# A change to a kernel

A Trainium2 kernel in Tile. Each change is traced through the code before it is run; then its result is given, and at the end why.

## The inputs

From the reference program:

~~~python
kernel_name = 'mk_conv_seq_d2_conv_nhwc96_6575f0'
~~~

The reference program's inputs, by name, type and shape:

~~~text
x: float32 [4, 128, 96, 96]
L0_conv_g_w: float32 [64, 128]
L0_conv_g_b: float32 [64]
L0_conv_theta_w: float32 [64, 128]
L0_conv_theta_b: float32 [64]
L0_conv_phi_w: float32 [64, 128]
L0_conv_phi_b: float32 [64]
L0_conv_W_w: float32 [128, 64]
L0_conv_W_b: float32 [128]
L0_conv_bn_gamma: float32 [128]
L0_conv_bn_beta: float32 [128]
L0_conv_bn_mean: float32 [128]
L0_conv_bn_var: float32 [128]
L1_conv_g_w: float32 [64, 128]
L1_conv_g_b: float32 [64]
L1_conv_theta_w: float32 [64, 128]
L1_conv_theta_b: float32 [64]
L1_conv_phi_w: float32 [64, 128]
L1_conv_phi_b: float32 [64]
L1_conv_W_w: float32 [128, 64]
L1_conv_W_b: float32 [128]
L1_conv_bn_gamma: float32 [128]
L1_conv_bn_beta: float32 [128]
L1_conv_bn_mean: float32 [128]
L1_conv_bn_var: float32 [128]
~~~

## The kernel

This version passes the check below. Parts that the changes do not touch are left out, as marked.

~~~python
from contextlib import ExitStack
import concourse.bass as bass
import concourse.tile as tile
from concourse import mybir
from concourse.bass import ts
from concourse.masks import make_identity
from concourse._compat import with_exitstack
F32 = mybir.dt.float32
I32 = mybir.dt.int32
AF = mybir.ActivationFunctionType
ALU = mybir.AluOpType
AX = mybir.AxisListType
PSUM = bass.MemoryType.PSUM
P = 128
B, C, CI, H, W = 4, 128, 64, 96, 96
HW = H * W
NK = (H // 2) * (W // 2)
QT = 512
NQ = HW // QT
KT = 128
NKT = NK // KT
GT = 6
CC = 4 * W
MC = 384
NMC = NK // MC
BN_EPS = 1e-5
PARAMS = ["g_w", "g_b", "theta_w", "theta_b", "phi_w", "phi_b", "W_w", "W_b",
          "bn_gamma", "bn_beta", "bn_mean", "bn_var"]
PT = 2 * QT
NP = HW // PT
KB = 2
NB = NKT // KB
FIRST = 7
NU = 4
UB = 3
UN = 4 * W
UK = UN // 4
TB = NKT // 2
STEPS = (8, 9, 11, 12, 14, 17, 20, 23)
THETAS = 6
ALONE = (1, 10)
LOADS = (4, 12)
STORE = 3
DRAIN = 15
FOLDS = (8, 9, 11, 12, 15), (17, 18, 20, 21, 24)
HALVES = (11, 1)
SOON = 8
NORM, PROJECT = (1, 11), (3, 13)
PREPARE = (1, 4, 10)
SQ = 32
EXPS = 5
WARM = (6, 3)
CYCLE = 2 * NB
ORDER = ((0, 0), (1, 0), (0, 1), (2, 0), (1, 1), (3, 0), (2, 1), (3, 1))
SHIFT = 35.0
SUM_MIN, SUM_MAX = 1e-20, 1e30
@with_exitstack
def shifted_blocks(ctx: ExitStack, tc: tile.TileContext, x: bass.AP, layers, out: bass.AP, flag):
    nc = tc.nc
    const = ctx.enter_context(tc.tile_pool(name="const", bufs=1))
    prep = ctx.enter_context(tc.tile_pool(name="prep", bufs=1))
    xp = ctx.enter_context(tc.tile_pool(name="xp", bufs=3))
    kvp = ctx.enter_context(tc.tile_pool(name="kvp", bufs=2))
    work = ctx.enter_context(tc.tile_pool(name="work", bufs=2))
    rowp = ctx.enter_context(
        tc.tile_pool(name="rowp", bufs=2, space=bass.MemoryType.DRAM)
    )
    ps_sc = ctx.enter_context(tc.tile_pool(name="ps_sc", bufs=2, space=PSUM))
    ps_av = ctx.enter_context(tc.tile_pool(name="ps_av", bufs=1, space=PSUM))
    ps_misc = ctx.enter_context(tc.tile_pool(name="ps_misc", bufs=2, space=PSUM))
    engines = {mybir.EngineType.PE, mybir.EngineType.DVE, mybir.EngineType.Activation,
               mybir.EngineType.SP, mybir.EngineType.Pool}
    ctx.enter_context(tc.manual_schedule(engines=engines))
    kept = const.tile([P, UN], F32, name="kept")
    ident, first_rows, late_rows = (kept[:, ts(i, P)] for i in range(3))
    make_identity(nc, ident)
    eps = const.tile([P, 1], F32, name="eps")
    nc.vector.memset(eps, BN_EPS)
    nshift = const.tile([P, 1], F32, name="nshift")
    nc.vector.memset(nshift, -SHIFT)
    ones = const.tile([P, CI], F32, name="ones")
    nc.vector.memset(ones, 1.0)
    notes = const.tile([P, len(ORDER) * NP + 1, 2], F32, name="notes")
    nc.vector.memset(notes, 0.0)
    stage = const.tile([P, NK], F32, name="stage")
    pooled = const.tile([P, 2, UB * UK], F32, name="pooled")
    sums = [const.tile([P, 2, UN], F32, name=f"sums_{i}") for i in range(2)]
    parts = const.tile([P, SQ], F32, name="parts")
    nc.vector.memset(parts, 1.0)
    limits = const.tile([P, 2], F32, name="limits")
    for i, limit in enumerate((SUM_MAX, 1.0 / SUM_MIN)):
        nc.vector.memset(limits[:, i : i + 1], limit)
    def new_x(b):
        return xp.tile([C, HW], F32, tag="x", name=f"x_{b}")
    def load_part(b, xt, i, n):
        src = x[b].rearrange("c h w -> c (h w)")
        nc.sync.dma_start(out=xt[:, ts(i, HW // n)], in_=src[:, ts(i, HW // n)])
    def load_x(b, n=6):
        xt = new_x(b)
        for i in range(n):
            load_part(b, xt, i, n)
        return xt
    def as_row(src):
        return src.rearrange("(o c) -> o c", o=1)
    def transposed(src, rows, cols, name, ps=None):
        if ps is None:
            ps = ps_misc.tile([P, QT], F32, tag="misc", name=f"{name}_ps")
        nc.tensor.transpose(ps[:cols, :rows], src, ident[:rows, :rows])
        t = const.tile([cols, rows], F32, name=name)
        nc.vector.tensor_copy(t, ps[:cols, :rows])
        return t
    def turned(dst, src):
        squares = [(i, j) for i in range(src.shape[0] // SQ) for j in range(src.shape[1] // SQ)]
        def step(some):
            for i, j in some:
                nc.vector.transpose(dst[ts(j, SQ), ts(i, SQ)], src[ts(i, SQ), ts(j, SQ)])
        return [lambda n=n: step(squares[n : n + 4]) for n in range(0, len(squares), 4)]
    class Layer:
        def __init__(self, l, p):
            self.l, self.p, self.col = l, p, {}
        def load_gphi(self, engines):
            self.gphi_nat = prep.tile([2 * CI, C], F32, tag="gphi_nat", name=f"gphi_nat_{self.l}")
            for i, key in enumerate(("g", "phi")):
                engines[i].dma_start(out=self.gphi_nat[ts(i, CI), :], in_=self.p[f"{key}_w"])
        def load_theta(self, engine):
            self.theta_nat = prep.tile([CI, C], F32, tag="theta_nat", name=f"theta_nat_{self.l}")
            engine.dma_start(out=self.theta_nat, in_=self.p["theta_w"])
        def load_W(self, engine):
            self.W_nat = prep.tile([C, CI], F32, tag="W_nat", name=f"W_nat_{self.l}")
            engine.dma_start(out=self.W_nat, in_=self.p["W_w"])
            self.g_b = prep.tile([C, CI], F32, tag="g_b", name=f"g_b_{self.l}")
            engine.dma_start(out=self.g_b, in_=self.p["g_b"].partition_broadcast(C))
        def make_std(self):
            self.std = prep.tile([C, 1], F32, name=f"std_{self.l}")
            nc.scalar.activation(self.std, self.col["bn_var"], AF.Sqrt, bias=eps)
        def make_gphi(self):
            self.gphi = transposed(self.gphi_nat, 2 * CI, C, f"gphiT_{self.l}")
        def make_theta(self, ps=None):
            self.theta = transposed(self.theta_nat, CI, C, f"thetaT_{self.l}", ps=ps)
        def make_scale(self):
            nc.vector.reciprocal(self.inv, self.std)
            nc.vector.tensor_mul(self.inv, self.inv, self.col["bn_gamma"])
            nc.vector.tensor_scalar(self.W_bn, self.W_nat, self.inv, None, ALU.mult)
        def steps_gphi(self):
            self.gphi = const.tile([C, 2 * CI], F32, name=f"gphiT_{self.l}")
            return turned(self.gphi, self.gphi_nat)
        def steps_mixed(self):
            low, high = slice(0, CI), slice(CI, P)
            g, phi = slice(0, CI), slice(CI, 2 * CI)
            m = self.mixed = const.tile([P, 7, CI], F32, name=f"mixed_{self.l}")
            w, theta = self.gphi, self.theta
            sub, add = nc.vector.tensor_sub, nc.vector.tensor_add
            def crossed():
                nc.scalar.copy(m[low, 3, :], theta[high])
                nc.scalar.copy(m[high, 1:3, :], w[low].rearrange("p (i c) -> p i c", i=2))
                nc.scalar.copy(m[high, 5, :], theta[low])
            def lower():
                sub(m[low, 1, :], w[low, g], w[low, phi])
                sub(m[low, 2, :], w[low, g], m[low, 3, :])
                sub(m[low, 4, :], w[low, g], theta[low])
                sub(m[low, 6, :], m[low, 1, :], theta[low])
                add(m[low, 5, :], m[low, 6, :], m[low, 3, :])
                sub(m[high, 0, :], w[high, g], m[high, 1, :])
            def upper():
                for i in (1, 2):
                    sub(m[high, i, :], m[high, i, :], w[high, phi])
                sub(m[high, 3, :], w[high, g], w[high, phi])
                sub(m[high, 4, :], w[high, g], theta[high])
                sub(m[high, 5, :], m[high, 5, :], theta[high])
            def crossed_again():
                nc.scalar.copy(m[high, 6, :], m[low, 6, :])
                nc.scalar.copy(m[low, 0, :], m[high, 0, :])
            def last():
                add(m[high, 6, :], m[high, 6, :], w[high, phi])
            return [crossed, lower, upper, crossed_again, last]
        def steps_theta(self):
            self.theta = const.tile([C, CI], F32, name=f"thetaT_{self.l}")
            return turned(self.theta, self.theta_nat)
        def steps_W(self):
            self.W = const.tile([2 * CI, C], F32, name=f"WT_{self.l}")
            self.W_bn = prep.tile([C, CI], F32, tag="W_bn", name=f"W_bn_{self.l}")
            self.inv = prep.tile([C, 1], F32, name=f"inv_{self.l}")
            twice = lambda: nc.scalar.copy(self.W[CI:, :], self.W[:CI, :])
            return [self.make_scale] + turned(self.W[:CI, :], self.W_bn) + [twice, self.make_shift]
        def make_shift(self):
            nc.vector.tensor_mul(self.g_b, self.g_b, self.W_bn)
            through = prep.tile([C, 1], F32, name=f"through_{self.l}")
            nc.vector.tensor_reduce(through, self.g_b, AX.X, ALU.add)
            shift = const.tile([C, 1], F32, name=f"shift_{self.l}")
            nc.vector.tensor_sub(shift, self.col["W_b"], self.col["bn_mean"])
            nc.vector.scalar_tensor_tensor(
                shift, shift, self.inv, self.col["bn_beta"], op0=ALU.mult, op1=ALU.add
            )
            nc.vector.tensor_add(shift, shift, through)
            self.shift = shift
    def columns(wanted, name, engine, rows=None):
        rows_given = rows
        if rows is None:
            rows = prep.tile([SQ, C], F32, name=f"rows_{name}")
        nc.vector.memset(rows, 0.0)
        for i, (w, key) in enumerate(wanted):
            n = w.p[key].shape[0]
            if n < C and rows_given is None:
                engine.dma_start(
                    out=rows[i : i + 1, :].rearrange("o (h n) -> o h n", n=n),
                    in_=as_row(w.p[key]).unsqueeze(1).to_broadcast([1, C // n, n]),
                )
                continue
            for h in range(C // n):
                engine.dma_start(out=rows[i : i + 1, ts(h, n)], in_=as_row(w.p[key]))
        def make(between=None):
            cols = const.tile([C, SQ if between is None else len(wanted)], F32, name=f"cols_{name}")
            for step in turned(cols if between is None else between, rows):
                step()
            if between is not None:
                nc.vector.tensor_copy(cols, between[:, : len(wanted)])
            for i, (w, key) in enumerate(wanted):
                w.col[key] = cols[:, i : i + 1]
        return make
    def two_banks(name):
        return [ps_misc.tile([P, QT], F32, tag="misc", name=f"{name}_{i}") for i in range(2)]
    def crosswise(part, take):
        def half(step):
            for c in range(2):
                for i in range(2):
                    out, lhsT, rhs = part(i, ts(i ^ step, CI), c)
                    nc.tensor.matmul(out, lhsT=lhsT, rhs=rhs, start=step == 0, stop=step == 1)
        return (lambda: half(0)), (lambda: half(1)), take
    class Block:
        def __init__(self, xt, w, store, name):
            self.xt, self.w, self.store, self.name = xt, w, store, name
            self.whole, self.gphi = False, stage
        def begin_keys(self):
            name = self.name
            self.phi = kvp.tile([P, NK], F32, tag="phi", name=f"phi_{name}")
            self.gT = kvp.tile([P, NKT, CI], F32, tag="gT", name=f"gT_{name}")
            self.centre = kvp.tile([P, 1], F32, tag="centre", name=f"centre_{name}")
            if not self.whole:
                self.thetas = rowp.tile([P, HW // 2], F32, tag="thetas", name=f"thetas_{name}")
        def keys_of(self, k, c, h):
            if self.whole:
                return self.phi[ts(h, CI), ts(2 * k + c, CI)]
            plane = h if k < TB else 1 - h
            return self.planes()[ts(h, CI), plane, ts(2 * (k % TB) + c, CI)]
        def planes(self):
            return self.phi.rearrange("p (i n) -> p i n", i=2)
        def chunk(self, k, rows):
            first, height, left, width = ((0, 8, 0, 64), (8, 8, 0, 64), (0, 16, 64, 32))[k % 3]
            first += k // 3 * 16
            pixels = self.xt[rows, :].rearrange("p (h w) -> p h w", w=W)
            return pixels[:, first : first + height, left : left + width]
        def pool(self, k, ps):
            w = self.chunk(k, slice(0, CI)).shape[2] // 2
            nc.vector.tensor_reduce(
                self.gphi[:, ts(k, KT)].rearrange("p (h w) -> p h w", w=w),
                ps.rearrange("p (h a w b) -> p h w a b", a=2, b=2, w=w),
                AX.XY,
                ALU.max,
            )
        def products(self, k, ps, upper=True, lower=True):
            pixels = self.chunk(k, slice(0, P))
            n = pixels.shape[1] // 2
            some = slice(0 if upper else n, 2 * n if lower else n)
            cols = slice(0 if upper else QT // 2, QT if lower else QT // 2)
            for c in range(2):
                nc.tensor.matmul(
                    ps[ts(c, CI), cols], lhsT=self.w.gphi[:, ts(c, CI)],
                    rhs=pixels[:, some, :], start=True, stop=True,
                )
        def banks(self, j):
            if j % 2 == 0:
                return two_banks(f"gphi_ps_{self.name}_{j}")
            ps = ps_sc.tile([P, PT], F32, tag="sc", name=f"gphi_ps_{self.name}_{j}")
            return [ps[:, ts(i, QT)] for i in range(2)]
        def pooled(self, j):
            pss = self.banks(j)
            for step in (self.products, self.pool):
                for i in range(2):
                    step(j * KB + i, pss[i])
        def pooled_first(self):
            pss = self.banks(0) + self.banks(1)
            self.products(0, pss[0])
            self.products(2, pss[2], lower=False)
            self.pool(0, pss[0])
            self.products(1, pss[1])
            self.pool(1, pss[1])
            self.products(2, pss[2], upper=False)
            self.products(3, pss[3])
            return pss[2:]
        def chunks(self, j):
            pss = two_banks(f"gphi_ps_{self.name}_{j}")
            def part(i, rows, c):
                return (
                    pss[i][ts(c, CI), :], self.w.gphi[rows, ts(c, CI)],
                    self.chunk(j * KB + i, rows),
                )
            def take():
                for i in range(2):
                    self.pool(j * KB + i, pss[i])
            return crosswise(part, take)
        def centring(self, n):
            centre, gphi = self.centre, self.gphi
            nc.vector.tensor_reduce(centre[CI:, :], gphi[CI:, : n * KT], AX.X, ALU.add)
            nc.vector.tensor_scalar(
                centre[CI:, :], centre[CI:, :], -1.0 / (n * KT), None, ALU.mult
            )
        def centred(self, keys):
            nc.scalar.activation(
                self.phi[CI:, keys], self.gphi[CI:, keys], AF.Identity, bias=self.centre[CI:, :]
            )
        def copied(self, keys):
            nc.scalar.copy(self.phi[:CI, keys], self.phi[CI:, keys])
        def batch(self, j):
            self.centred(ts(j, KB * KT))
            self.copied(ts(j, KB * KT))
        def square(self, i, k):
            tiles = ts(i, GT)
            g = self.gphi[:CI, :].rearrange("p (t k) -> p t k", k=KT)
            for c in range(CI // 32):
                nc.vector.transpose(
                    self.gT[ts(k, 32), tiles, ts(c, 32)], g[ts(c, 32), tiles, ts(k, 32)]
                )
    class Unit:
        def __init__(self, blk, u):
            self.blk, self.u, self.name = blk, u, f"{blk.name}_{u}"
            self.s = stage.rearrange("p (i n) -> p i n", n=UN)
            self.opens = u % 2 == 0
            self.steps = (
                (self.shared, self.shared_sum), (self.second, self.second_sum),
                (self.third, self.third_sum), (self.fourth, self.fourth_sum),
                (self.fifth, self.fifth_sum), (self.sixth, self.sixth_sum),
                (self.seventh, self.seventh_sum), (self.eighth, self.eighth_sum),
            )
        def columns(self, j):
            return ts(UB * self.u + j, UN)
        def pixels(self, j, rows, u=None):
            halves = self.blk.xt[rows, :].rearrange("p (c n) -> p c n", c=2)
            return halves[:, :, ts(UB * (self.u if u is None else u) + j, UN)]
        def build(self):
            low, high = slice(0, CI), slice(CI, P)
            one, two = sums
            def load(dst, src):
                return lambda: nc.sync.dma_start(out=dst(), in_=src())
            def add(dst, src):
                return lambda: nc.gpsimd.dma_start(out=dst(), in_=src(), accum_op=ALU.add)
            def x(j, rows):
                return lambda: self.pixels(j, rows)
            def of(tile, rows):
                return lambda: tile[rows]
# ... lines 350 to 367 left out
        def both(self, *some):
            self.pss = two_banks(f"unit_ps_{self.name}")
            self.A, self.B = (ps[:, :UN] for ps in self.pss)
            for c in range(2):
                for bank, (lhsT, rhs) in zip(self.pss, some):
                    nc.tensor.matmul(
                        bank[ts(c, CI), :UN], lhsT=lhsT, rhs=rhs[:, c, :], start=True, stop=True
                    )
        def mixed(self, rows, i):
            return self.blk.w.mixed[rows, i, :]
        def shared(self):
            low, high = slice(0, CI), slice(CI, P)
            self.both(
                (self.mixed(low, 0), sums[1][low]), (self.mixed(high, 0), self.pixels(0, high))
            )
        def shared_sum(self):
            nc.scalar.copy(self.s[:, 5, :], self.B)
            nc.scalar.copy(kept, self.A)
        def second(self):
            low, high = slice(0, CI), slice(CI, P)
            self.both(
                (self.mixed(low, 1), self.pixels(1, low)), (self.mixed(high, 2), sums[1][high])
            )
            nc.scalar.copy(self.s[:, 4, :], self.A)
        def second_sum(self):
            nc.vector.tensor_add(self.s[:, 3, :], self.s[:, 4, :], self.B)
        def third(self):
            low, high = slice(0, CI), slice(CI, P)
            self.both(
                (self.blk.w.gphi[low, :CI], sums[0][low]), (self.mixed(high, 1), sums[0][high])
            )
            nc.scalar.copy(self.s[:, 1, :], self.A)
        def third_sum(self):
            first = self.s[:, 5, :] if self.opens else kept
            nc.vector.tensor_add(self.s[:, 5, :], first, self.A)
            nc.vector.tensor_sub(self.s[:, 2, :], self.s[:, 1, :], self.B)
            nc.vector.tensor_add(self.s[:, 3, :], self.s[:, 3, :], self.s[:, 2, :])
        def fourth(self):
            low, high = slice(0, CI), slice(CI, P)
            self.both(
                (self.mixed(low, 4), self.pixels(2, low)),
                (self.mixed(high, 4), self.pixels(2, high)),
            )
            nc.scalar.copy(self.s[:, 0, :], self.A)
        def fourth_sum(self):
            nc.vector.tensor_add(self.s[:, 1, :], self.s[:, 1, :], self.A)
            nc.vector.tensor_add(self.s[:, 5, :], self.s[:, 0, :], self.B)
        def fifth(self):
            low, high = slice(0, CI), slice(CI, P)
            self.both(
                (self.mixed(low, 2), sums[0][low]), (self.blk.w.gphi[high, CI:], sums[0][high])
            )
        def fifth_sum(self):
            nc.vector.tensor_sub(self.s[:, 1, :], self.s[:, 1, :], self.A)
            nc.vector.tensor_sub(self.s[:, 2, :], self.B, self.s[:, 2, :])
            nc.vector.tensor_sub(self.s[:, 0, :], self.s[:, 0, :], self.B)
            nc.vector.tensor_sub(self.s[:, 3, :], self.s[:, 2, :], self.s[:, 4, :])
        def sixth(self):
            low, high = slice(0, CI), slice(CI, P)
            self.both(
                (self.mixed(low, 3), sums[0][low]), (self.mixed(high, 3), self.pixels(1, high))
            )
# ... lines 430 to 441 left out
        def seventh(self):
            low, high = slice(0, CI), slice(CI, P)
            self.both((self.mixed(low, 5), sums[0][low]), (self.mixed(high, 5), sums[1][high]))
        def seventh_sum(self):
            bias = self.blk.w.col["theta_b"]
            for i, ps in ((1, self.B), (4, self.A)):
                nc.vector.scalar_tensor_tensor(
                    self.s[:, i, :], ps, bias, self.s[:, i, :], op0=ALU.add, op1=ALU.add
                )
            self.put_theta(0, 1)
        def eighth(self):
            low, high = slice(0, CI), slice(CI, P)
            self.both((self.mixed(low, 6), sums[0][low]), (self.mixed(high, 6), sums[0][high]))
        def eighth_sum(self):
            nc.vector.tensor_sub(self.s[:, 4, :], self.s[:, 4, :], self.A)
            nc.vector.tensor_sub(self.s[:, 0, :], self.s[:, 0, :], self.A)
            nc.vector.tensor_add(self.s[:, 0, :], self.s[:, 0, :], self.B)
            self.put_theta(1, 4)
        def put_theta(self, j, i):
            nc.sync.dma_start(out=self.blk.thetas[:, self.columns(j)], in_=self.s[:, i, :])
        def pool(self, side, j, i):
            nc.vector.tensor_reduce(
                pooled[:, side, ts(j, UK)].rearrange("p (h w) -> p h w", w=W // 2),
                self.s[:, i, :].rearrange("p (h a w b) -> p h w a b", a=2, b=2, w=W // 2),
                AX.XY,
                ALU.max,
            )
        def pools(self):
            return [
                (11, lambda: self.pool(0, 0, 5)), (13, lambda: self.pool(1, 0, 3)),
                (16, lambda: self.pool(1, 1, 3)), (18, lambda: self.pool(0, 1, 2)),
                (19, lambda: self.pool(0, 2, 5)), (23, lambda: self.pool(1, 2, 0)),
                (21, lambda: self.square(0)), (22, lambda: self.square(1)),
            ] + ([(23, self.centring), (26, self.spread)] if self.u == 0 else [(24, self.spread)])
        def centring(self):
            centre = self.blk.centre
            nc.vector.tensor_reduce(centre[:CI, :], pooled[:CI, 1, :], AX.X, ALU.add)
            nc.vector.tensor_scalar(
                centre[:CI, :], centre[:CI, :], -1.0 / (UB * UK), None, ALU.mult
            )
        def spread(self):
            src = pooled[:, 1, :].rearrange("p (b k) -> p b k", k=32)
            planes = self.blk.planes().rearrange("p i (t k) -> p i t k", k=KT)
            if self.u == 0:
                nc.scalar.copy(self.blk.centre[CI:, :], self.blk.centre[:CI, :])
            dst = planes[:, :, :, ts(self.u, 32)]
            nc.scalar.activation(dst[:, 0], src, AF.Identity, bias=self.blk.centre)
            for h in range(2):
                nc.scalar.copy(dst[ts(1 - h, CI), 1], dst[ts(h, CI), 0])
        def square(self, side):
            src = pooled[ts(side, CI), 0, :].rearrange("p (b k) -> p b k", k=32)
            for c in range(CI // 32):
                nc.vector.transpose(
                    self.blk.gT[ts(self.u, 32), ts(side, TB), ts(c, 32)], src[ts(c, 32)]
                )
    class Pair:
        def __init__(self, blk, p, number):
            self.blk, self.p, self.number = blk, p, number
            self.name = f"{blk.name}_{p}"
            self.es = {}
            self.last = number == len(ORDER) * NP - 1
        def runs(self, full):
            if self.blk.whole:
                return full[:, ts(self.p, PT)].rearrange("p (r n) -> p r n", r=2)
            return full.rearrange("p (r n) -> p r n", r=2)[:, :, ts(self.p, QT)]
        def theta(self, ps):
            for h in range(2):
                nc.tensor.matmul(
                    ps[ts(h, CI), :], lhsT=self.blk.w.theta,
                    rhs=self.runs(self.blk.xt)[:, h, :], start=True, stop=True,
                )
        def load_theta(self):
            self.th = work.tile([P, QT], F32, tag="theta", name=f"theta_{self.name}", bufs=3)
            nc.sync.dma_start(out=self.th, in_=self.blk.thetas[:, ts(self.p, QT)])
        def theta_alone(self):
            pss = two_banks(f"theta_ps_{self.name}")
            def make():
                for c in range(2):
                    for r in range(2):
                        nc.tensor.matmul(
                            pss[r][ts(c, CI), :], lhsT=self.blk.w.theta[ts(r, CI), :],
                            rhs=self.runs(self.blk.xt)[ts(r, CI), c, :],
                            start=True, stop=True,
                        )
            def take():
                self.take_theta(pss[0])
                nc.vector.tensor_add(self.th, self.th, pss[1])
            return make, take
        def take_theta(self, ps):
            self.th = work.tile([P, QT], F32, tag="theta", name=f"theta_{self.name}", bufs=3)
            nc.scalar.activation(self.th, ps, AF.Identity, bias=self.blk.w.col["theta_b"])
        def scores(self, k):
            ps = ps_sc.tile([P, PT], F32, tag="sc", name=f"sc_{self.name}_{k}")
            for i in range(4):
                h, c = i % 2, i // 2
                nc.tensor.matmul(
                    ps[ts(c, CI), ts(h, QT)], lhsT=self.blk.keys_of(k, c, h),
                    rhs=self.th[ts(h, CI), :], start=True, stop=True,
                )
            e = work.tile([P, PT], F32, tag="exp", name=f"exp_{self.name}_{k}", bufs=EXPS)
            nc.scalar.activation(e, ps, AF.Exp, bias=nshift)
            self.es[k] = e
        def add_up(self, k):
            e = self.es[k]
            if k == 1:
                self.sum = work.tile([P, PT], F32, tag="sum", name=f"sum_{self.name}")
                nc.vector.tensor_add(self.sum, self.es[0], e)
            elif k > 1 and not (self.last and k == NKT - 1):
                nc.vector.tensor_add(self.sum, self.sum, e)
        def values(self, k):
            if k == 0:
                self.av = ps_av.tile([P, PT], F32, tag="av", name=f"av_{self.name}")
# ... lines 554 to 561 left out
            if k == NKT - 1 and not self.last:
                self.halves = work.tile([P, PT], F32, tag="halves", name=f"halves_{self.name}")
                nc.scalar.copy(self.halves, self.av)
        def last_denominators(self):
# ... lines 566 to 568 left out
            den = ps_sc.tile([P, PT], F32, tag="sc", name="den_last_ps")[:, :n]
            for part in (self.sum, self.es[NKT - 1]):
                for i in range(2):
                    for h in range(2):
                        nc.tensor.matmul(
                            den[ts(2 * h + i, SQ), :], lhsT=ones[:, :SQ],
                            rhs=part[:, h * QT + i * n : h * QT + (i + 1) * n],
                            start=part is self.sum, stop=part is not self.sum,
# ... lines 577 to 580 left out
            for k in range(n // P):
# ... lines 582 to 586 left out
                for h in range(2):
                    even, odd = (slice(q * SQ, (q + 1) * SQ) for q in (2 * h, 2 * h + 1))
                    nc.scalar.copy(other[even, cols], own[odd, cols])
                    nc.gpsimd.tensor_copy(own[odd, cols], own[even, cols])
        def folds(self):
            low, high, n = slice(0, CI), slice(CI, P), QT // 2
            quads = [(i, i ^ 1, i % 2) for i in range(P // SQ)]
            folded = lambda: self.sum[:, :n]
            def cross():
                self.turned = work.tile(
                    [P, QT], F32, tag="turned", name=f"turned_{self.name}", bufs=1
                )
                nc.sync.dma_start(out=self.turned[low], in_=self.sum[high, :QT])
                nc.sync.dma_start(out=self.turned[high], in_=self.sum[low, QT:])
            def add():
                for h in range(2):
                    nc.gpsimd.dma_start(
                        out=self.turned[ts(h, CI)], in_=self.sum[ts(h, CI), ts(h, QT)],
                        accum_op=ALU.add,
                    )
            def cross_again():
                for i, j, k in quads:
                    nc.sync.dma_start(
                        out=folded()[ts(i, SQ)], in_=self.turned[ts(j, SQ), ts(k, n)]
                    )
            def add_again():
                for i, j, k in quads:
                    nc.gpsimd.dma_start(
                        out=folded()[ts(i, SQ)], in_=self.turned[ts(i, SQ), ts(k, n)],
                        accum_op=ALU.add,
                    )
            def turn():
                turned, m = self.turned[:, :n], n // SQ
                nc.vector.transpose(turned, folded())
                nc.vector.tensor_reduce(
                    parts[:, :m], turned.rearrange("p (b k) -> p b k", k=SQ), AX.X, ALU.add
                )
                both = work.tile([P, 2, SQ], F32, tag="both", name=f"both_{self.name}", bufs=1)
# ... lines 625 to 627 left out
                self.rc = self.halves[:, QT:]
                row = rowp.tile([2, QT], F32, tag="row", name=f"row_{self.name}")
                for i in range(P // SQ):
                    nc.sync.dma_start(
                        out=row[i // 2 : i // 2 + 1, ts(i % 2, n)].rearrange(
                            "o (b k) -> o b k", k=SQ
                        ),
                        in_=both[i * SQ : i * SQ + m, 1, :],
                    )
                for h in range(2):
                    nc.sync.dma_start(
                        out=self.rc[ts(h, CI), :],
                        in_=row[h : h + 1, :].to_broadcast([CI, QT]),
                    )
            return cross, add, cross_again, add_again, turn
        def turn(self, h):
            if h == 0:
                self.turned = work.tile(
                    [P, QT], F32, tag="turned", name=f"turned_{self.name}", bufs=1
                )
            nc.vector.transpose(self.turned, self.sum[:, ts(h, QT)])
            nc.vector.tensor_reduce(
                parts[:, ts(h, QT // SQ)],
                self.turned.rearrange("p (b k) -> p b k", k=SQ), AX.X, ALU.add,
            )
        def invert(self):
            four = late_rows[:SQ, :].rearrange("p (k q) -> p k q", q=SQ)
            both = work.tile([P, 2, SQ], F32, tag="both", name=f"both_{self.name}", bufs=1)[:SQ]
            for k in range(P // SQ):
                nc.vector.transpose(four[:, k, :], parts[ts(k, SQ), :])
            nc.vector.tensor_reduce(
                both[:, 0, :], four.rearrange("p k q -> p q k"), AX.X, ALU.add
            )
            nc.vector.reciprocal(both[:, 1, :], both[:, 0, :])
            nc.vector.tensor_reduce(notes[:SQ, self.number, :], both, AX.X, ALU.add)
            self.rc = self.halves[:, QT:]
            rows = stage[CI : CI + 4, : QT // 2]
            nc.sync.dma_start(
                out=rows.rearrange("r (b k) -> r b k", k=SQ), in_=both[:, 1, :]
            )
            for i in range(4):
                nc.sync.dma_start(
                    out=self.rc[ts(i // 2, CI), ts(i % 2, QT // 2)],
                    in_=rows[i : i + 1, :].unsqueeze(1).to_broadcast([1, CI, QT // 2]),
                )
        def add_halves(self):
            self.y = self.halves[:, :QT]
            if self.number < late:
                nc.gpsimd.dma_start(out=self.y, in_=self.halves[:, QT:], accum_op=ALU.add)
            else:
                nc.vector.tensor_add(self.y, self.y, self.halves[:, QT:])
        def normalise(self):
            nc.vector.tensor_mul(self.y, self.y, self.rc)
        def multiply(self):
            self.pss = two_banks(f"W_ps_{self.name}")
            for c in range(2):
                for h in range(2):
                    nc.tensor.matmul(
                        self.pss[h][ts(c, CI), :], lhsT=self.blk.w.W[ts(h, CI), ts(c, CI)],
                        rhs=self.y[ts(h, CI), :], start=True, stop=True,
                    )
        def add(self):
            here = self.runs(self.blk.xt)
            if self.number < late:
                for h in range(2):
                    nc.scalar.activation(
                        self.halves[:, ts(h, QT)], self.pss[h], AF.Identity,
                        bias=self.blk.w.shift,
                    )
                nc.gpsimd.dma_start(
                    out=here, in_=self.halves.rearrange("p (r n) -> p r n", r=2),
                    accum_op=ALU.add,
                )
            else:
                for h in range(2):
                    dst = here[:, h, :]
                    nc.vector.scalar_tensor_tensor(
                        dst, self.pss[h], self.blk.w.shift, dst, op0=ALU.add, op1=ALU.add
                    )
                self.put()
        def put(self):
            if self.blk.store is not None:
                nc.sync.dma_start(out=self.runs(self.blk.store), in_=self.runs(self.blk.xt))
        def finish(self, check, result):
            n = QT // 2
            good = check()
            y = work.tile([P, PT], F32, tag="halves", name=f"halves_{self.name}")
            for i in range(2):
                rows = [slice(r, r + 1) for r in range(2)] if i == 0 else [slice(0, 2)]
                for r in rows:
                    here = [t.rearrange("p (r n) -> p r n", r=2)[:, r, ts(i, n)] for t in (y, self.av)]
                    rc = self.rc[:, ts(i, n)].unsqueeze(1).to_broadcast([P, r.stop - r.start, n])
                    nc.vector.tensor_mul(*here, rc)
            last = ps_sc.tile([P, PT], F32, tag="sc", name=f"W_ps_{self.name}")
            both = last.rearrange("p (r n) -> p r n", r=2)[:, :, :n]
            pss = [two_banks(f"W_ps_{self.name}"), [last[:, ts(h, QT)] for h in range(2)]]
            for i in range(2):
                for r in range(2):
                    for c in range(2):
                        for h in range(2):
                            nc.tensor.matmul(
                                pss[i][h][ts(c, CI), :n],
                                lhsT=self.blk.w.W[ts(h, CI), ts(c, CI)],
                                rhs=y[ts(h, CI), r * QT + i * n : r * QT + (i + 1) * n],
                                start=r == 0, stop=r == 1,
                            )
            result(good)
            def part(full, i):
                return self.runs(full)[:, :, ts(i, n)]
            for i in range(2):
                here = part(self.blk.xt, i)
                sums = [(here, both)]
                if i == 0:
                    sums = [(here[:, h, :], pss[0][h][:, :n]) for h in range(2)]
                for dst, ps in sums:
                    nc.vector.scalar_tensor_tensor(
                        dst, ps, self.blk.w.shift, dst, op0=ALU.add, op1=ALU.add
                    )
                nc.sync.dma_start(out=part(self.blk.store, i), in_=here)
    def thetas(both):
        pss = two_banks(f"theta_ps_{both[0].name}")
        def part(i, rows, c):
            pair = both[i]
            return (
                pss[i][ts(c, CI), :], pair.blk.w.theta[rows, :],
                pair.runs(pair.blk.xt[rows, :])[:, c, :],
            )
        def take():
            for i in range(2):
                both[i].take_theta(pss[i])
        return crosswise(part, take)
    ws = [Layer(l, p) for l, p in enumerate(layers)]
    ws[0].load_gphi((nc.scalar, nc.sync))
    xs = {0: load_x(0, 12)}
    ws[0].load_theta(nc.scalar)
    first_cols = columns(
        [(ws[0], "theta_b"), (ws[0], "bn_var"), (ws[1], "bn_var")], "first", nc.scalar,
        first_rows[:SQ, :],
    )
    nc.scalar.preload_act_table(AF.Sqrt)
    rest = ("bn_gamma", "bn_beta", "bn_mean", "W_b")
    other_cols = columns(
        [(w, key) for w in ws for key in rest] + [(ws[1], "theta_b")], "other", nc.sync
    )
    ws[0].load_W(nc.sync)
    blocks = []
    for b, l in ORDER:
        store = out[b].rearrange("c h w -> c (h w)") if l else None
        blocks.append(Block(None, ws[l], store, f"{b}_{l}"))
    def set_x(n):
        blocks[n].xt = xs[ORDER[n][0]]
    def begin(n):
        blocks[n].begin_keys()
    pairs = [Pair(blk, p, n * NP + p) for n, blk in enumerate(blocks) for p in range(NP)]
    total = len(pairs) * NB
    warm = ps_av.tile([P, PT], F32, tag="av", name="warm_ps")
    idle = nc.const_aps.tensor(1.0, (P, P), F32)
    def busy(n):
        for i in range(n):
            nc.tensor.matmul(warm[:, :P], lhsT=idle, rhs=idle, start=True, stop=True)
    set_x(0)
    blocks[0].whole = True
    begin(0)
    b0 = blocks[0]
    busy(WARM[0])
    ws[0].make_gphi()
    busy(WARM[1])
    for step in ws[0].steps_theta():
        step()
    first_cols(late_rows[:, :SQ])
    second_batch = b0.pooled_first()
    b0.centring(KB)
    b0.batch(0)
    for j in range(1, FIRST):
        if j == 1:
            for i in range(KB):
                b0.pool(KB + i, second_batch[i])
        else:
            b0.pooled(j)
        if j == 3:
            th = ps_sc.tile([P, PT], F32, tag="sc", name="theta_ps_0")[:, :QT]
            pairs[0].theta(th)
            pairs[0].take_theta(th)
        if j >= GT // KB:
            b0.square(0, j - GT // KB)
        if j < FIRST - 1:
            b0.batch(j)
        if j == 1:
            for w in ws:
                w.make_std()
            nc.scalar.preload_act_table(AF.Exp)
    xs[1] = load_x(1)
    after = {8: [other_cols]}
    for i, step in enumerate(ws[0].steps_mixed()):
        after[3 + i] = after.get(3 + i, []) + [step]
    for i, step in enumerate(ws[0].steps_W()):
        after[(10, 11, 12, 13, 17)[i]] = [step]
    after[9] = [lambda: ws[1].load_gphi((nc.sync, nc.sync)), lambda: ws[1].load_theta(nc.sync)]
    after[17] += [lambda: ws[1].load_W(nc.sync)]
    steps = [lambda i=i: late_steps("gphi", i) for i in range(4)]
    steps += [lambda i=i: late_steps("theta", i) for i in range(2)]
    steps += [lambda i=i: late_steps("mixed", i) for i in range(5)]
    steps += [lambda i=i: late_steps("W", i) for i in range(5)]
    made = {}
    def late_steps(what, i):
        if i == 0:
            made[what] = getattr(ws[1], f"steps_{what}")()
        made[what][i]()
    for i, step in enumerate(steps):
        after[CYCLE + i // len(PREPARE) * CYCLE + PREPARE[i % len(PREPARE)]] = [step]
    keys = {1 + 3 * j: (0, FIRST + j) for j in range(NB - FIRST)}
    squares = {k: [(1, k)] for k in range(4)} | {5: [(2, k) for k in range(4)]}
    stages, tails = {}, {}
    def later(t, step):
        tails.setdefault(t, []).append(step)
    for n in range(1, len(blocks)):
        first = (n - 1) * NP * NB // CYCLE * CYCLE
        later(first, lambda n=n: set_x(n))
        later(first + STEPS[3], lambda n=n: begin(n))
        for u in range(NU):
            unit, cycle = Unit(blocks[n], u), first + u * CYCLE
            for i, t in enumerate(STEPS):
                if i == 0 and not unit.opens:
                    continue
                assert cycle + t not in stages
                stages[cycle + t] = (unit, i)
            for i, step in unit.build() + unit.pools():
                later(cycle + i, step)
    loads = {
        2 * CYCLE + 7 + i // 2 * CYCLE + i % 2 * 7: (2, i) for i in range(6)
    } | {
        14 * CYCLE + 14 + (i + 1) // 2 * CYCLE - i % 2 * 7: (3, i) for i in range(6)
    }
    late = len(pairs) - 2
    ends = {
        total - 3: (NKT - 8,), total - 2: (NKT - 7,), total - 1: (NKT - 6, NKT - 5),
        total: range(NKT - 4, NKT),
    }
    gone, pending = [], (None, None)
    for t in range(total + 1):
        q, s = 2 * (t // CYCLE), t % CYCLE
        even, odd = pairs[q : q + 2] if t < total else (None, None)
        first, second, take = None, *pending
        pending = (None, None)
        unit, stage_of = stages.get(t, (None, None))
        assert unit is None or (t not in keys and second is None)
        if t in keys:
            n, i = keys[t]
            first, *pending = blocks[n].chunks(i)
        elif unit:
            first, take = unit.steps[stage_of]
        elif t == THETAS:
            first, *pending = thetas(pairs[1:3])
        elif 0 < q < NP - 1 and s in ALONE:
            second, take = pairs[q + 1 + ALONE.index(s)].theta_alone()
        elif t == total - 1:
            second, take = even.multiply, even.add
        elif gone and s in PROJECT:
            pair = gone[PROJECT.index(s)]
            second, take = pair.multiply, pair.add
            later(t + STORE, pair.put)
        if t < total:
            now, j = divmod(t, NB)
            if s == 0 and q:
                gone = pairs[q - 2 : q]
            if s == 0 and q < late:
                for pair, at in zip((even, odd), FOLDS):
                    for i, step in zip(at, pair.folds()):
                        later(t + i, step)
            for i, at in enumerate(LOADS):
                if s == at and NP - 1 <= q < len(pairs) - 1 - i:
                    pairs[q + 1 + i].load_theta()
            if q == late and s == DRAIN:
                nc.gpsimd.drain()
            if t in loads:
                b, i = loads[t]
                if i == 0:
                    xs[b] = new_x(b)
                load_part(b, xs[b], i, 6)
        for i in range(KB):
            if t < total:
                pairs[now].scores(j * KB + i)
            if i == 0 and first:
                first()
        if second:
            second()
        for i in range(KB):
            if t < total:
                pairs[now].add_up(j * KB + i)
            if i == 0 and take:
                take()
        if t == 1:
            b0.batch(FIRST - 1)
        if t - 2 in keys:
            b0.batch(keys[t - 2][1])
        if t:
            before, j = divmod(t - 1, NB)
            for k in ends.get(t, range(j * KB, (j + 1) * KB)):
                pairs[before].values(k)
        if t < total:
            for i, pair in enumerate(gone):
                if s == NORM[i]:
                    pair.normalise()
            for i, pair in enumerate((even, gone[1] if gone else None)):
                if pair is None:
                    continue
                sooner = q == late and i == 0
                if sooner and s in (SOON, SOON + 1):
                    pair.turn(s - SOON)
                if s == (SOON + 2 if sooner else HALVES[i]):
                    pair.add_halves()
                if sooner and s == SOON + 2:
                    pair.invert()
            if q == late and s == 15:
                even.normalise()
        if t == total - 1:
            odd.last_denominators()
        for i, k in squares.get(t, []):
            b0.square(i, k)
        for step in tails.pop(t, []):
            step()
        for step in after.pop(t, []):
            step()
    assert not after and not tails
    good = const.tile([P, 2], F32, name="good")
    def check():
        ps = ps_sc.tile([P, PT], F32, tag="sc", name="good_ps")[:1, :1]
        nc.vector.tensor_reduce(good, notes.rearrange("p n w -> p w n"), AX.X, ALU.add)
        nc.vector.tensor_tensor(good, good, limits, op=ALU.is_le)
        for i in range(2):
            nc.tensor.matmul(
                ps, lhsT=ones[:, :1], rhs=good[:, i : i + 1], start=i == 0, stop=i == 1
            )
        return ps
    def result(ps):
        nc.vector.tensor_scalar(flag, ps, 2 * P - 0.5, None, ALU.is_lt)
    pairs[-1].finish(check, result)
@with_exitstack
def general_blocks(ctx: ExitStack, tc: tile.TileContext, x: bass.AP, layers, out: bass.AP):
    nc = tc.nc
    const = ctx.enter_context(tc.tile_pool(name="const", bufs=1))
    prep = ctx.enter_context(tc.tile_pool(name="prep", bufs=2))
    xp = ctx.enter_context(tc.tile_pool(name="xp", bufs=2))
    yp = ctx.enter_context(tc.tile_pool(name="yp", bufs=1))
    kvp = ctx.enter_context(tc.tile_pool(name="kvp", bufs=2))
    work = ctx.enter_context(tc.tile_pool(name="work", bufs=3))
    ps_max = ctx.enter_context(tc.tile_pool(name="ps_max", bufs=3, space=PSUM))
    ps_sc = ctx.enter_context(tc.tile_pool(name="ps_sc", bufs=2, space=PSUM))
    ps_av = ctx.enter_context(tc.tile_pool(name="ps_av", bufs=2, space=PSUM))
    ps_misc = ctx.enter_context(tc.tile_pool(name="ps_misc", bufs=1, space=PSUM))
    ident = const.tile([P, P], F32, name="ident")
    make_identity(nc, ident)
    eps = const.tile([P, 1], F32, name="eps")
    nc.vector.memset(eps, BN_EPS)
    def load_x(b):
        xt = xp.tile([C, HW], F32, tag="x", name=f"x_{b}")
        src = x[b].rearrange("c h w -> c (h w)")
        n = 6
        for i in range(n):
            nc.gpsimd.dma_start(out=xt[:, ts(i, HW // n)], in_=src[:, ts(i, HW // n)])
        return xt
    def as_column(src):
        return src.rearrange("(c o) -> c o", o=1)
    def column(src, name):
        t = const.tile([src.shape[0], 1], F32, name=name)
        nc.gpsimd.dma_start(out=t, in_=as_column(src))
        return t
    def transposed(src, rows, cols, name):
        ps = ps_misc.tile([P, QT], F32, tag="misc", name=f"{name}_ps")
        nc.tensor.transpose(ps[:cols, :rows], src, ident[:rows, :rows])
        t = const.tile([cols, rows], F32, name=name)
        nc.vector.tensor_copy(t, ps[:cols, :rows])
        return t
    def load_layer(l, p):
        w = {}
        for name, pair in (("theta", ("theta", "theta")), ("gphi", ("g", "phi"))):
            nat = prep.tile([2 * CI, C], F32, tag="wnat", name=f"{name}_nat_{l}")
            bias = const.tile([2 * CI, 1], F32, name=f"{name}_b_{l}")
            for i, key in enumerate(pair):
                nc.gpsimd.dma_start(out=nat[ts(i, CI), :], in_=p[f"{key}_w"])
                nc.gpsimd.dma_start(out=bias[ts(i, CI), :], in_=as_column(p[f"{key}_b"]))
# ... lines 1009 to 1015 left out
        std = const.tile([C, 1], F32, name=f"std_{l}")
        nc.scalar.activation(std, var, AF.Sqrt, bias=eps)
        inv = const.tile([C, 1], F32, name=f"inv_{l}")
        nc.vector.reciprocal(inv, std)
        nc.vector.tensor_mul(inv, inv, gamma)
        shift = const.tile([C, 1], F32, name=f"shift_{l}")
# ... lines 1022 to 1024 left out
        W_nat = prep.tile([C, CI], F32, tag="Wnat", name=f"W_nat_{l}")
        nc.gpsimd.dma_start(out=W_nat, in_=p["W_w"])
        W_bn = prep.tile([C, CI], F32, tag="Wbn", name=f"W_bn_{l}")
# ... lines 1028 to 1030 left out
    def keys_and_values(xt, w, name):
        gphi = kvp.tile([P, NK], F32, tag="gphi", name=f"gphi_{name}")
        phi1 = kvp.tile([CI + 1, NK], F32, tag="phi1", name=f"phi1_{name}")
        gT = kvp.tile([P, NKT, 2 * CI], F32, tag="gT", name=f"gT_{name}")
        nc.gpsimd.memset(phi1[CI:, :], 1.0)
        nc.gpsimd.memset(gT[:, :, CI:], 1.0)
        def pooled(r):
            ps = ps_sc.tile([P, QT], F32, tag="sc", name=f"gphi_ps_{name}_{r}")
# ... lines 1039 to 1041 left out
            full = work.tile([P, CC], F32, tag="full", name=f"full_{name}_{r}")
            nc.scalar.activation(full, ps[:, :CC], AF.Identity, bias=w["gphi_b"])
            half = work.tile([P, CC // 2], F32, tag="half", name=f"half_{name}_{r}")
            fv = full.rearrange("p (n d) -> p n d", d=2)
            nc.vector.tensor_max(half, fv[:, :, 0], fv[:, :, 1])
            hv = half.rearrange("p (h d w) -> p h d w", d=2, w=W // 2)
            nc.vector.tensor_max(
                gphi[:, ts(r, CC // 4)].rearrange("p (h w) -> p h w", w=W // 2),
# ... lines 1050 to 1052 left out
        def spread(i):
            keys = ts(i, GT * KT)
            nc.scalar.copy(phi1[:CI, keys], gphi[CI:, keys])
            ps = ps_max.tile([P, QT], F32, tag="mx", name=f"gT_ps_{name}_{i}")
            for j in range(GT):
# ... lines 1058 to 1064 left out
        per = GT * KT * 4 // CC
# ... lines 1066 to 1071 left out
    def stage1(xt, w, phis, name):
        th = work.tile([P, QT], F32, tag="theta", name=f"theta_{name}")
        mx = work.tile([P, QT // P, NMC], F32, tag="mxs", name=f"mx_{name}")
        nm = work.tile([P, QT // P], F32, tag="nm", name=f"nm_{name}")
        def theta():
            ps = ps_misc.tile([P, QT], F32, tag="misc", name=f"theta_ps_{name}")
            nc.tensor.matmul(ps, lhsT=w["theta"], rhs=xt, start=True, stop=True)
            nc.scalar.activation(th, ps, AF.Identity, bias=w["theta_b"])
        def pair(a, c):
            pss = []
            for h in range(2):
                ps = ps_max.tile([P, QT], F32, tag="mx", name=f"max_ps_{name}_{a}_{c + h}")
# ... lines 1084 to 1095 left out
        def negmax():
            nc.vector.tensor_reduce(nm, mx, AX.X, ALU.max, negate=True)
        def row():
            ps = ps_misc.tile([P, QT], F32, tag="misc", name=f"m_ps_{name}")
            for a in range(QT // P):
                nc.tensor.transpose(ps[:1, ts(a, P)], nm[:, a : a + 1], ident)
            nc.scalar.copy(th[CI : CI + 1, :], ps[:1, :])
# ... lines 1103 to 1111 left out
    def finish(av, xt, w, dst, store, name):
        rc = work.tile([CI, QT], F32, tag="rc", name=f"rc_{name}")
        y = work.tile([CI, QT], F32, tag="y", name=f"y_{name}")
        def recip(i):
            nc.vector.reciprocal(rc[:, ts(i, P)], av[CI:, ts(i, P)])
        def norm():
            nc.vector.tensor_mul(y, av[:CI, :], rc)
        def project():
            ps = ps_misc.tile([P, QT], F32, tag="misc", name=f"W_ps_{name}")
            nc.tensor.matmul(ps, lhsT=w["W"], rhs=y, start=True, stop=True)
            nc.vector.scalar_tensor_tensor(
                dst, ps, w["shift"], xt, op0=ALU.add, op1=ALU.add
            )
            if store is not None:
                nc.gpsimd.dma_start(out=store, in_=dst)
# ... lines 1127 to 1130 left out
    def run(steps):
        for s in sorted(steps):
            steps[s]()
    def stage2(th, phi1, gT, hooks, name):
        av = ps_av.tile([P, QT], F32, tag="av", name=f"av_{name}")
        es = {}
        def scores(k):
            ps = ps_sc.tile([P, QT], F32, tag="sc", name=f"sc_{name}_{k}")
            nc.tensor.matmul(
                ps, lhsT=phi1[:, ts(k, KT)], rhs=th[: CI + 1, :], start=True, stop=True
            )
            e = work.tile([P, QT], F32, tag="exp", name=f"exp_{name}_{k}", bufs=4)
            nc.scalar.activation(e, ps, AF.Exp)
            es[k] = e
# ... lines 1145 to 1155 left out
    def block(xt, w, yt, store, name):
        gphi, phi1, gT = keys_and_values(xt, w, name)
        phis = (phi1, gphi)
        th, first = stage1(xt[:, ts(0, QT)], w, phis, f"{name}_0")
        run(first)
        ending = {}
        for i in range(NQ):
# ... lines 1163 to 1171 left out
            else:
                dst = work.tile([C, QT], F32, tag="out", name=f"out_{tag}")
# ... lines 1174 to 1177 left out
    xt = load_x(0)
    ws = [load_layer(l, p) for l, p in enumerate(layers)]
    for b in range(B):
        nxt = load_x(b + 1) if b + 1 < B else None
        yt = yp.tile([C, HW], F32, tag="y1", name=f"y1_{b}")
        block(xt, ws[0], yt, None, f"{b}_0")
        block(yt, ws[1], None, out[b].rearrange("c h w -> c (h w)"), f"{b}_1")
        xt = nxt
def nonlocal_blocks(tc: tile.TileContext, x: bass.AP, layers, out: bass.AP):
    with tc.tile_pool(name="flag", bufs=1) as pool:
        flag = pool.tile([1, 1], I32, name="flag")
        shifted_blocks(tc, x, layers, out, flag)
        bad = tc.nc.values_load(flag[0:1, 0:1])
        with tc.If(bad > 0):
            general_blocks(tc, x, layers, out)
_INS = ["x"] + [f"L{l}_conv_{p}" for l in range(2) for p in PARAMS]
_OUTS = [((B, C, H, W), "float32")]
def kernel(**inputs):
# ... lines 1196 to 1202 left out
    for name in _INS:
        a = _np.ascontiguousarray(inputs[name])
        arrays[f"in_{name}_dram"] = a
        args[name] = nc.dram_tensor(f"in_{name}_dram", a.shape, _mybir.dt.from_np(a.dtype), kind="ExternalInput").ap()
    outs = []
    for i, (shape, dtype) in enumerate(_OUTS):
        dt = _mybir.dt.from_np(_np.dtype(dtype))
        outs.append(nc.dram_tensor(f"out_{i}_dram", shape, dt, kind="ExternalOutput").ap())
# ... lines 1211 to 1217 left out
~~~

## The check

Each version is built for the chip and then run in the instruction-level simulator with its race detector on. The run must end, and the outputs must be finite and agree with the reference within bounds. A version can fail by a data race, a semaphore race, a deadlock, NaN or inf, wrong values, a read of memory that it has not written, or a refusal by the build. The simulator fills memory that was never written with NaN and refuses most reads of bytes that still belong to an earlier tile. Tile gives a tile its slot at its first write; tiles of one tag take their slots in the order in which the code first writes them, while other ready work may be reordered; a deadlock over slots is found when the kernel is built.

## Change 1, to the kernel above

~~~diff
--- before.py
+++ after.py
@@ -835,7 +835,7 @@
         made[what][i]()
     for i, step in enumerate(steps):
         after[CYCLE + i // len(PREPARE) * CYCLE + PREPARE[i % len(PREPARE)]] = [step]
-    keys = {1 + 3 * j: (0, FIRST + j) for j in range(NB - FIRST)}
+    keys = {4 * j: (0, FIRST + j) for j in range(NB - FIRST)}
     squares = {k: [(1, k)] for k in range(4)} | {5: [(2, k) for k in range(4)]}
     stages, tails = {}, {}
     def later(t, step):
@@ -873,7 +873,8 @@
         assert unit is None or (t not in keys and second is None)
         if t in keys:
             n, i = keys[t]
-            first, *pending = blocks[n].chunks(i)
+            half, *pending = blocks[n].chunks(i)
+            first, second = (first, half) if t == 0 else (half, second)
         elif unit:
             first, take = unit.steps[stage_of]
         elif t == THETAS:
~~~

### Trace

1. The diff by hunk.
 - Hunk 1: `keys` becomes `{4 * j: (0, FIRST + j) ...}`. With `NB - FIRST = 9 - 7 = 2` entries it goes from {1:(0,7), 4:(0,8)} to {0:(0,7), 4:(0,8)}. It moves the use of PSUM tag "misc", the pooling into `stage`, and `batch(7)`.
 - Hunk 2: the first half of `chunks` goes to `second` when t = 0 and stays `first` otherwise. No pool, shape or semaphore call is added.

2. Names at t=0. `first, second, take = None, *pending` gives None, None, None. `stages` begins at `first + STEPS[0]` = 8, so `unit` is None and the assert holds. `half, *pending` takes half 0 and leaves a two-item list. `(first, half)` makes `first` None and `second` half 0. The call `if second: second()` therefore emits it after scores(0) and scores(1).

3. t=1: `second, take` are half 1 and `take`. No branch overwrites them: 1 is not in `keys`, `THETAS` is 6, q is 0, and `gone` is empty. t=4: pending from t=3 is (None, None), so `(half, second)` gives half 0 and None. t=5 runs half 1 and take, and t=6 runs `thetas`. The second group is unchanged from the earlier version.

4. Does another "misc" pair come between half 0 at t=0 and half 1 at t=1? Tag "misc" has 2 slots. Before the loop `pooled(6)` takes both, since j is even, and its two `self.pool` reads precede the loop on VectorE. Half 0 waits for those reads. The next pair, from `chunks(8)`, is first written at t=4, after `take` at t=1 has emitted its reads. `after` has nothing before t=3. Slots turn over in order.

5. Is there a cycle? PE order is scores 0, 1, half 0, scores 2, 3, half 1, values 0, 1. Half 0 needs pools 12 and 13, already queued on VectorE with no dependence on later PE work. Scores 2 and 3 need exp 0 and 1 to free "sc". VectorE at t=1 runs `add_up(2)`, pools 14 and 15, then `add_up(3)`. Pool 14 needs half 1, which needs only exp 1 through scores 3. With `EXPS = 5`, exp(5) at t=2 needs values(0), emitted at t=1 after half 1. Every wait points backwards.

6. Are the inputs of half 0 there? `chunk(14)` has 14 % 3 = 2, first row 64, 16 rows; `chunk(15)` starts at row 80, 8 rows. `load_x(0, 12)` wrote all parts earlier in the program, 8 rows each, so Tile makes PE wait for them. `w.gphi` comes from `make_gphi`. Nothing has changed `xt` by then.

7. Accumulation and row tiles. In `half`, step 0 puts bank i on rows i and step 1 puts bank i on rows 1-i. A bank is thus written from two different row tiles, where the Trainium skill's PSUM page warns that overlapping writes collide. Is the gap now too small? Between the halves stand scores 2 and 3, eight matmuls alternating between both row halves. The TensorE page states that matmuls finish in program order, and scores 3 also waits for exp 1. Its matmuls on each row half must pass before half 1 starts, so half 0 has finished. The `start` clear covers only the quadrants of its own c, and no other group uses these banks meanwhile.

8. Pool output and `batch(7)`. Pools 14 and 15 write `stage` columns 1792 to 2047 at t=1. Readers then: `batch(6)` reads 1536 to 1791, and `square(1, k)` reads tiles 6 to 11, all disjoint. `t - 2 in keys` now fires at t=2 for `batch(7)`, after pools 14 and 15. `batch(8)` stays at t=6. Score tiles 14 and 15 are read at t=7, tiles 16 and 17 at t=8.

9. Value tiles: `squares[5]` reads tiles 12 to 17, with 14 and 15 pooled at t=1 and 16 and 17 by `take` at t=5, which precedes `squares` in the body. `values(12)` comes at t=7. `Unit` writes to `stage` start only at t=8 or later, behind these reads.

10. `values` and `build` are partly left out, but their positions do not move. No operand, space or engine is new.

11. Weighing: no fault found. The riskiest new access is half 0 at t=0 taking the "misc" banks right after `pooled(6)`; it is closed by the pool reads already queued on VectorE. The row-tile gap is closed by scores 2 and 3. The forecast is a pass.

Verdict before the run: it passes the check (chance of passing: 93 in 100).

### Result

The version failed with a data race.

~~~text
PsumBankConflict: PSUM bank conflict (core 0): PE WRITE(gphi_ps_0_0_7_0_278) and the earlier PE WRITE(gphi_ps_0_0_7_0_278) both use PSUM bank 7, partitions 0-31, and nothing orders them: the earlier instruction is PE instruction #51 and engine PE is only synchronized with PE instructions through #50. PSUM collision: two Tensor Engine matmuls from different row tiles (stationary operands at SBUF partitions 0 and 64, tiling mode 64x64) write the same PSUM bank quadrant (partitions 0-63 and 0-63) without ordering. The PE array runs different row tiles of one tiling mode concurrently; on trn2 this is NRT error 1004 (PSUM_COLLISION) at 4 or more fp32 columns per matmul and silently wrong sums at 1-2 columns.
Prior Instruction I-294 :  PE Matmult wait:S[DVE_49]>=44 out=[dt.float32@gphi_ps_0_0_7_0_278_set:[[512, 64], [1, 512]]] in=[dt.float32@x_0_112_set+6208:[[9216, 64], [96, 16], [1, 32]], dt.float32@gphiT_0_160_set:[[128, 64], [1, 64]]] start_tensor_calc=True stop_tensor_calc=False tile_size=(64, 64) tile_position=(0, 0) 
Current Instruction I-316 :  PE Matmult out=[dt.float32@gphi_ps_0_0_7_0_278_set:[[512, 64], [1, 512]]] in=[dt.float32@x_0_112_set+596032:[[9216, 64], [96, 16], [1, 32]], dt.float32@gphiT_0_160_set+8192:[[128, 64], [1, 64]]] start_tensor_calc=False stop_tensor_calc=True tile_size=(64, 64) tile_position=(64, 0) 
~~~

## Trying a fix

The message names two matmuls into `gphi_ps_0_0_7_0`, bank 7: PE #51 from row tile (0, 0), half 0's first, and half 1's from row tile (64, 0), with PE synchronized only through #50. Both halves come from `chunks(7)`. Under hunk 2, t = 0 emits scores 0, scores 1, then half 0. At t = 1, scores 3 waits for exp 1 to free its "sc" slot, and exp 1 waited only for scores 1, which now ends before #51. Queue order does not separate row tiles. The line `first, second = (first, half) if t == 0 else (half, second)` set this off. Half 0 must precede scores 1, so that the exp 1 wait covers it. The `first` position supplies that without another instruction, and `keys` keeps its new times; group 8 at t = 4 already has this order.

~~~diff
--- before.py
+++ after.py
@@ -874,6 +874,5 @@
         if t in keys:
             n, i = keys[t]
-            half, *pending = blocks[n].chunks(i)
-            first, second = (first, half) if t == 0 else (half, second)
+            first, *pending = blocks[n].chunks(i)
         elif unit:
             first, take = unit.steps[stage_of]
~~~

Half 0 now stands between scores 0 and scores 1. Scores 3 waits for exp 1, hence for scores 1 and everything PE issued before it, and half 1 follows. The start at t = 0 stays. Half 0 still needs the pool reads of `pooled(6)`, already queued on VectorE, so moving it ahead of scores 1 closes no cycle. No tile or byte is added. A hidden ordering fault elsewhere is the remaining, small risk. Chance of passing: 94 in 100.

The patched version passed the check.

The run confirms that moving half 0 ahead of scores 1 cures the reported conflict; the patched version was not run on a chip. The wait of scores 3 now covers half 0, with no ordering added. The patch gives up half 0's place after scores 1 and keeps the new times in `keys`. Moving half 1 and `take` to t = 2, behind scores 5, is another place to mend, which no run tested.

## Why change 1 failed

The rule, from the PSUM page: software must order writes of two row tiles to one bank, so a wait that PE passes between the halves must prove half 0 done. Before the change scores 5 supplied it through exp 3, since scores 3 followed half 0.

Chip: unclear. Eight matmuls lie between the failing halves, and the TensorE page has matmuls start and end in program order, so an overlap may never occur.

The trace in hindsight. Step 7 went wrong. It asked the right question, then closed it with "scores 3 also waits for exp 1" and "so half 0 has finished". Step 5's own PE order, "scores 0, 1, half 0, scores 2, 3, half 1", shows that this wait proves nothing about half 0. Comparing with the older placement would have shown it: `if i == 0 and first` leaves a score tile after half 0, and a later "sc" reuse waits on that tile.

Step 7 also took in-order completion as ordering, although the PSUM page it cites leaves different row tiles to software. Step 3's "The second group is unchanged" holds: at t=4 scores 9 follows half 0, and scores 11 waits for exp 9. Step 11 repeats step 7's false closure. The offsets, tile ranges and slot turns of steps 4, 6, 8 and 9 recount correctly.

To carry over. When a change moves one of two matmul groups that write the same PSUM bank from different row tiles, find the wait that PE passes between the groups. Check that the PE instruction it proves complete is the last matmul of the first group or a later one, not one issued before it.
